# A change to a kernel

A Trainium2 kernel in raw Bass. Each change is traced through the code before it is run; then its result is given, and at the end why.

## The inputs

The reference program's inputs, by name, type and shape:

~~~text
x: float32 [16, 128, 128]
ctx_1024: float32 [16, 128, 128]
L0_xattn_Wq: float32 [128, 128]
L0_xattn_bq: float32 [128]
L0_xattn_Wk: float32 [128, 128]
L0_xattn_bk: float32 [128]
L0_xattn_Wv: float32 [128, 128]
L0_xattn_bv: float32 [128]
L0_xattn_Wo: float32 [128, 128]
L0_xattn_bo: float32 [128]
L0_ffn_Wr: float32 [128, 16]
L0_ffn_Wg: float32 [16, 128, 64]
L0_ffn_Wu: float32 [16, 128, 64]
L0_ffn_Wd: float32 [16, 64, 128]
L0_ffn_Sg: float32 [128, 128]
L0_ffn_Su: float32 [128, 128]
L0_ffn_Sd: float32 [128, 128]
~~~

## The kernel

This version passes the check below. Parts that the changes do not touch are left out, as marked.

~~~python
from contextlib import ExitStack
import numpy as np
import concourse.bass as bass
from concourse import mybir
F32 = mybir.dt.float32
F32R = mybir.dt.float32r
F16 = mybir.dt.float16
BF16 = mybir.dt.bfloat16
ALU = mybir.AluOpType
ACT = mybir.ActivationFunctionType
AX_X = mybir.AxisListType.X
P = 128
H, DH = 16, 8
HG = 4
NHG = H // HG
NB = 2
T = NB * P
E, FE = 16, 64
NCH = E * FE // P + 1
SHARED = NCH - 1
EPS = 1e-5
BIAS_A = 1000.0
BIAS_SCALE = 16384.0
SPLIT_SLOPES = 7
SMALL_SLOPES = 4
SROWS = 4 * DH
ZROWS = 96
AROWS = ZROWS + 2
def at_start(i):
    return isinstance(i, int) and i == 0
# ... lines 31 to 37 left out
def xattn_moe_kernel(nc, x, ctxT, wqkvoT, bqk, bv, bo, wgT, wuT, wd, wr, c_ident, c_dist, out):
    NG = x.shape[1] // NB
# ... lines 40 to 44 left out
    with stack:
        def sb(name, shape, dt=F32):
            return stack.enter_context(nc.sbuf_tensor(name, shape, dt))
        def psum(name, shape):
            return stack.enter_context(nc.psum_tensor(name, shape, F32))
        def sem(name):
            return stack.enter_context(nc.semaphore(name))
        x_all = sb("x_all", [P, NG * NB, P])
        x1_all = sb("x1_all", [P, NG * NB, P])
        wT = sb("wT", [P, 4, P])
        bqk_sb = sb("bqk_sb", [P, 2])
# ... lines 56 to 64 left out
        slope_lo = sb("slope_lo", [P, SPLIT_SLOPES, P], F16)
        slope_small = sb("slope_small", [P, SMALL_SLOPES, P], BF16)
        neg_half, eps_sb = sb("neg_half", [P, NB]), sb("eps_sb", [P, NB])
        ctx_g = sb("ctx_g", [P, T])
        stats1, mv1 = sb("stats1", [P, NB, 6]), sb("mv1", [P, NB, 2])
        ve1, rstd1 = sb("ve1", [P, NB]), sb("rstd1", [P, NB])
        xn, xnT = sb("xn", [P, NB, P]), sb("xnT", [P, T])
        qk_hi, qk_lo = sb("qk_hi", [P, 2, T], F16), sb("qk_lo", [P, 2, T], F16)
        qs, ks = sb("qs", [AROWS, H, T], F16), sb("ks", [AROWS, H, T], F16)
        v_aug = sb("v_aug", [P, NB, 2, 4, 32])
        nmax = sb("nmax", [P, NB, H])
        nsplit = sb("nsplit", [P, NB, 2, H], F16)
# ... lines 77 to 94 left out
        th, tg = sb("th", [P, 2, T]), sb("tg", [P, 2, T])
        hid = sb("hid", [P, NCH, T])
        y = sb("y", [P, NB, P])
        carrier = sb("carrier", [P, 1])
        cw_dram = nc.dram_tensor("cw_dram", [NG, E, T], F32, kind="Internal").ap()
        ps_s = [psum("ps_s0", [P, 512]), psum("ps_s1", [P, 512])]
        ps_st = [psum("ps_st0", [P, 512]), psum("ps_st1", [P, 512])]
        ps_pv = psum("ps_pv", [P, 512])
        ps_up = [psum("ps_up0", [P, 2, T]), psum("ps_up1", [P, 2, T])]
        ps_m = psum("ps_m", [P, 512])
        ps_nm = ps_s[0][0:2 * H, 0:P // 2].bitcast(F16)
        ps_qk, ps_v = ps_s[0], ps_s[1][:, 0:T]
        ps_x2T, ps_cwT, ps_dn = ps_m[:, 0:T], ps_m[0:E, 0:T], ps_m[:, 0:T]
        ps_lg, ps_xT = ps_m[:, T:T + NB * E], ps_m[:, T:2 * T]
        ps_aT, ps_o = ps_pv[:, 0:P], ps_pv[:, P:2 * P]
        s_x, s_wqkvo, s_small, s_const, s_wexp = (sem(n) for n in ("s_x", "s_wqkvo", "s_small", "s_const", "s_wexp"))
        s_ctx, s_stack, s_cwd, s_crep, s_out = (sem(n) for n in ("s_ctx", "s_stack", "s_cwd", "s_crep", "s_out"))
        s_nm = [sem("s_nm0"), sem("s_nm1")]
        pool_setup, dve_setup, act_setup = sem("pool_setup"), sem("dve_setup"), sem("act_setup")
        xT_mm, qk_mm, v_mm, s_mm, nm_mm, st_mm, pv_mm, pvT_mm, aT_mm, o_mm, x2T_mm, lg_mm, cwT_mm, up_mm, dn_mm = (
            sem(n) for n in ("xT_mm", "qk_mm", "v_mm", "s_mm", "nm_mm", "st_mm", "pv_mm", "pvT_mm", "aT_mm", "o_mm",
                             "x2T_mm", "lg_mm", "cwT_mm", "up_mm", "dn_mm"))
        xT_sb, qkhi_sb, nm_sb, exp_sb, pvev_sb, aT_sb, x2hi_sb, lexp_sb, cwT_sb, tanh_sb = (
            sem(n) for n in ("xT_sb", "qkhi_sb", "nm_sb", "exp_sb", "pvev_sb", "aT_sb", "x2hi_sb", "lexp_sb", "cwT_sb",
                             "tanh_sb"))
        st1_sb, mv1_sb, xn_sb, qklo_sb, v_sb, max_sb, nh_sb, ns_sb, rden_sb, attn_sb, x1_sb, st2_sb, mv2_sb, x2n_sb = (
            sem(n) for n in ("st1_sb", "mv1_sb", "xn_sb", "qklo_sb", "v_sb", "max_sb", "nh_sb", "ns_sb", "rden_sb",
                             "attn_sb", "x1_sb", "st2_sb", "mv2_sb", "x2n_sb"))
        x2lo_sb, lmax_sb, lsh_sb, route_sb, cw_sb, tg_sb, hid_sb, y_sb = (
            sem(n) for n in ("x2lo_sb", "lmax_sb", "lsh_sb", "route_sb", "cw_sb", "tg_sb", "hid_sb", "y_sb"))
        ve1_sb, rstd1_sb, xb_sb, ve2_sb, rstd2_sb, hc_sb = (
            sem(n) for n in ("ve1_sb", "rstd1_sb", "xb_sb", "ve2_sb", "rstd2_sb", "hc_sb"))
        own = sem("pool_own")
        stack_pads = sem("stack_pads")
        ROUTE = 6
        def run_steps(eng, step):
            step(None, None, 0)
            step(None, 0, 1)
            step(0, 1, 2)
            with eng.Fori(1, NG - 2) as k:
                step(k, k + 1, k + 2)
            step(NG - 2, NG - 1, None)
            step(NG - 1, None, None)
        block = stack.enter_context(nc.Block())
        @block.sync
        def _(sp):
            def load_ctx(p):
                if not at_start(p):
                    sp.wait_ge(v_mm, p)
                sp.dma_start(ctx_g[:], ctxT[:, bass.ds(p * T, T)]).then_inc(s_ctx, 16)
            def stacks(p):
                if not at_start(p):
                    sp.wait_ge(st_mm, 2 * NHG * p)
                sp.wait_ge(qkhi_sb, 2 * p + 2)
                sp.wait_ge(qklo_sb, 2 * p + 2)
                if at_start(p):
                    sp.wait_ge(stack_pads, 3)
                for t, (a, b) in enumerate(((qk_hi, qk_hi), (qk_hi, qk_lo), (qk_lo, qk_hi), (qk_lo, qk_lo))):
                    sp.dma_start(qs[DH * t:DH * (t + 1), :, :], a[:, 0, :]).then_inc(s_stack, 16)
                    sp.dma_start(ks[DH * t:DH * (t + 1), :, :], b[:, 1, :]).then_inc(s_stack, 16)
            def shift_rows(a, b):
                sp.wait_ge(nm_sb, 2 * a + b + 1)
                sp.dma_start(qs[ZROWS:AROWS, :, b * P:(b + 1) * P], nmT[:, b, :]).then_inc(s_nm[b], 16)
            def spread_weights(f):
                sp.wait_ge(cwT_sb, f + 1)
# ... lines 160 to 166 left out
            def store(f):
                sp.wait_ge(y_sb, f + 1)
                sp.dma_start(out[:, bass.ds(f * NB, NB), :], y[:]).then_inc(s_out, 16)
            def step(f, a, p):
                if p is not None:
                    load_ctx(p)
                if a is not None:
                    shift_rows(a, 0)
                if f is not None:
                    spread_weights(f)
                if a is not None:
                    shift_rows(a, 1)
                if p is not None:
                    stacks(p)
                if f is not None:
                    store(f)
            sp.dma_start(x_all[:, 0:NB, :], x[:, 0:NB, :]).then_inc(s_x, 16)
            sp.dma_start(ident[:], c_ident).then_inc(s_const, 16)
            sp.dma_start(wT[:], wqkvoT).then_inc(s_wqkvo, 16)
            sp.dma_start(bqk_sb[:], bqk).then_inc(s_wqkvo, 16)
            sp.dma_start(dist16[:], c_dist).then_inc(s_const, 16)
            sp.dma_start(bv_rep[:], bass.AP(bv.tensor, 0, [[0, P], [1, P]])).then_inc(s_small, 16)
            sp.dma_start(bo_rep[:], bass.AP(bo.tensor, 0, [[0, P], [1, P]])).then_inc(s_small, 16)
            step(None, None, 0)
            sp.wait_ge(s_x, 16)
            sp.dma_start(x_all[:, NB:, :], x[:, NB:, :]).then_inc(s_x, 16)
            sp.dma_start(wg_sb[:], wgT).then_inc(s_wexp, 16)
            sp.dma_start(wu_sb[:], wuT).then_inc(s_wexp, 16)
            sp.dma_start(wr_sb[:], wr).then_inc(s_wexp, 16)
            sp.dma_start(wd_sb[:], wd).then_inc(s_wexp, 16)
            step(None, 0, 1)
            step(0, 1, 2)
            with sp.Fori(1, NG - 2) as k:
                step(k, k + 1, k + 2)
            step(NG - 2, NG - 1, None)
            step(NG - 1, None, None)
            sp.wait_ge(s_out, 16 * NG)
        @block.tensor
        def _(pe):
            mm = nc.tensor.matmul
            def project_x(p):
                pe.wait_ge(xn_sb, p + 1)
                if at_start(p):
                    pe.wait_ge(s_const, 32)
                for b in range(NB):
                    last = nc.tensor.transpose(ps_xT[:, b * P:(b + 1) * P], xn[:, b, :], ident[:])
                last.then_inc(xT_mm, 1)
            def project_qk(p):
                pe.wait_ge(xT_sb, p + 1)
                pe.wait_ge(s_ctx, 16 * p + 16)
                if at_start(p):
                    pe.wait_ge(dve_setup, 2)
                    pe.wait_ge(s_wqkvo, 32)
                else:
                    pe.wait_ge(max_sb, 2 * NHG * p - 1)
                    pe.wait_ge(nm_sb, 2 * p)
                mm(ps_qk[:, 0:T], wT[:, 0, :], xnT[:], start=True, stop=True)
                mm(ps_qk[:, T:2 * T], wT[:, 1, :], ctx_g[:], start=True, stop=True).then_inc(qk_mm, 1)
            def project_v(p):
                if not at_start(p):
                    pe.wait_ge(max_sb, 2 * NHG * p)
                for b in range(NB):
                    last = mm(ps_v[:, b * P:(b + 1) * P], ctx_g[:, b * P:(b + 1) * P], wT[:, 2, :], start=True, stop=True)
                last.then_inc(v_mm, 1)
            def scores(a, b, g):
                bank, n = ps_s[g % 2], 2 * NHG * a + NHG * b + g
                if b == 0 and g == 0:
                    pe.wait_ge(s_stack, 128 * a + 128)
                    if at_start(a):
                        pe.wait_ge(own, 8)
                        pe.wait_ge(stack_pads, 3)
                elif b == 0 and g == 1:
                    pe.wait_ge(v_sb, a + 1)
                else:
                    pe.wait_ge(max_sb, n - 1)
                    if b == 1 and g == 0:
                        pe.wait_ge(nm_sb, 2 * a + 1)
                if g == 0:
                    mm(bank[:], dist16[:], slope_hi[:, 0:HG, :], start=True, stop=False, skip_group_check=True)
# ... lines 246 to 250 left out
            def shift_T(a, b):
                pe.wait_ge(ns_sb, 2 * a + b + 1)
                nc.tensor.transpose(ps_nm, nsplit[:, b, :, :].rearrange("p s h -> p (s h)"), ident16[:]).then_inc(nm_mm, 1)
            def scores_T(a, b, g):
                bank = ps_st[g % 2]
                if at_start(a) and b == 0:
                    if g >= 2:
                        pe.wait_ge(exp_sb, g - 1)
                else:
                    pe.wait_ge(exp_sb, 2 * NHG * a + NHG * b + g - 1)
                if g == 0:
                    pe.wait_ge(s_nm[b], 16 * a + 16)
# ... lines 263 to 281 left out
            def weigh_values(a, b):
                pe.wait_ge(exp_sb, 2 * NHG * a + NHG * (b + 1))
                if b == 0:
                    pe.wait_ge(v_sb, a + 1)
                if not (at_start(a) and b == 0):
                    pe.wait_ge(x1_sb, 2 * a + b)
                for r in range(2):
                    n = (3, 1)[r]
                    for c in range(4):
                        h = 3 * c if r == 0 else 12 + c
                        last = mm(ps_pv[32 * c:32 * c + 32, r * 3 * P:(r * 3 + n) * P], v_aug[:, b, r, c, :],
                                  probs[:, b, h * P:(h + n) * P], start=True, stop=True, skip_group_check=True)
                last.then_inc(pv_mm, 1)
            def values_T(a, b):
                pe.wait_ge(pvev_sb, 2 * a + b + 1)
                for l in range(4):
                    last = nc.tensor.transpose(ps_pv[:, l * P:(l + 1) * P], pv_sb[:, l * P:(l + 1) * P], ident[:])
                last.then_inc(pvT_mm, 1)
            def attention_T(a, b):
                pe.wait_ge(attn_sb, 2 * a + b + 1)
                nc.tensor.transpose(ps_aT, attn[:], ident[:]).then_inc(aT_mm, 1)
            def project_out(a, b):
                pe.wait_ge(aT_sb, 2 * a + b + 1)
                mm(ps_o, attnT[:], wT[:, 3, :], start=True, stop=True).then_inc(o_mm, 1)
# ... lines 306 to 322 left out
            def weights_T(f):
                pe.wait_ge(cw_sb, f + 1)
                for b in range(NB):
                    last = nc.tensor.transpose(ps_cwT[:, b * P:(b + 1) * P], cw[:, b, :], ident[:])
                last.then_inc(cwT_mm, 1)
            def up(f, c):
                if not (at_start(f) and c < 2):
                    pe.wait_ge(hid_sb, NCH * f + max(c - 1, 0))
                for k, (hi, lo) in enumerate(((wg_hi, wg_lo), (wu_hi, wu_lo))):
                    for n, (w, u) in enumerate(((lo, x2_hi), (hi, x2_lo), (hi, x2_hi))):
                        last = mm(ps_up[c % 2][:, k, :], w[:, c, :], u[:], start=(n == 0), stop=(n == 2))
                last.then_inc(up_mm, 1)
            def down(f, chunks):
                if chunks[0] == 0 and at_start(f):
                    pe.wait_ge(pool_setup, 1)
                for c in chunks:
                    if c == SHARED:
                        pe.wait_ge(hid_sb, NCH * f + NCH)
                    elif c % 2 == 0:
                        pe.wait_ge(hc_sb, (NCH - 1) // 2 * f + c // 2 + 1)
                    for b in range(NB):
                        last = mm(ps_dn[:, b * P:(b + 1) * P], hid[:, c, b * P:(b + 1) * P], wd_sb[:, c, :],
                                  start=(c == 0 and b == 0), stop=(c == SHARED), skip_group_check=True)
                if chunks[-1] == SHARED:
                    last.then_inc(dn_mm, 1)
            def step(f, a, p):
                fs, as_, ps = f is not None, a is not None, p is not None
                if as_:
                    scores(a, 0, 0)
                    scores(a, 0, 1)
                if fs: expert_in_T(f)
                if as_: scores(a, 0, 2)
                if fs: router(f)
                if as_: scores(a, 0, 3)
                if fs: up(f, 0)
                if as_: shift_T(a, 0)
                if fs:
                    up(f, 1)
                    up(f, 2)
                for g in range(NHG):
                    if as_:
                        scores_T(a, 0, g)
                        scores(a, 1, g)
                    if fs:
                        if g == 1: weights_T(f)
                        up(f, 3 + g)
                if as_: shift_T(a, 1)
                if ps: project_x(p)
                if as_: weigh_values(a, 0)
                if fs: up(f, 7)
                if ps:
                    project_qk(p)
                    project_v(p)
                if as_: values_T(a, 0)
                if fs: up(f, 8)
                if as_:
                    scores_T(a, 1, 0)
                    attention_T(a, 0)
                    scores_T(a, 1, 1)
                    project_out(a, 0)
                    scores_T(a, 1, 2)
                if fs: down(f, range(0, 2))
                if as_: scores_T(a, 1, 3)
                if fs: down(f, range(2, 6))
                if as_: weigh_values(a, 1)
                if fs: down(f, range(6, NCH))
                if as_:
                    values_T(a, 1)
                    attention_T(a, 1)
                    project_out(a, 1)
            run_steps(pe, step)
        @block.scalar
        def _(act):
            fn = nc.scalar.activation
            def x_T(p):
                act.wait_ge(xT_mm, p + 1)
                fn(xnT[:], ps_xT, ACT.Copy).then_inc(xT_sb, 1)
            def qk_high(p):
                act.wait_ge(qk_mm, p + 1)
                if at_start(p):
                    act.wait_ge(dve_setup, 2)
                else:
                    act.wait_ge(s_stack, 128 * p)
                for k in range(2):
                    fn(qk_hi[:, k, :], ps_qk[:, k * T:(k + 1) * T], ACT.Identity, bias=bqk_sb[:, k:k + 1]).then_inc(qkhi_sb, 1)
            def shift_copy(a, b):
                act.wait_ge(nm_mm, 2 * a + b + 1)
                if not at_start(a):
                    act.wait_ge(s_nm[b], 16 * a)
                fn(nmT[:, b, :], ps_nm, ACT.Copy).then_inc(nm_sb, 1)
            def exponential(a, b, g):
                act.wait_ge(st_mm, 2 * NHG * a + NHG * b + g + 1)
                if g == 0 and not at_start(a):
                    act.wait_ge(pv_mm, 2 * a + b - 1)
                fn(probs[:, b, g * HG * P:(g + 1) * HG * P], ps_st[g % 2][:], ACT.Exp).then_inc(exp_sb, 1)
            def values_copy(a, b):
                act.wait_ge(pv_mm, 2 * a + b + 1)
                if not (at_start(a) and b == 0):
                    act.wait_ge(pvT_mm, 2 * a + b)
                fn(pv_sb[:], ps_pv[:], ACT.Copy).then_inc(pvev_sb, 1)
            def attention_copy(a, b):
                act.wait_ge(aT_mm, 2 * a + b + 1)
                if not (at_start(a) and b == 0):
                    act.wait_ge(o_mm, 2 * a + b)
                fn(attnT[:], ps_aT, ACT.Copy).then_inc(aT_sb, 1)
            def x2_high(f):
                act.wait_ge(x2T_mm, f + 1)
                if not at_start(f):
                    act.wait_ge(up_mm, NCH * f)
                fn(x2_hi[:], ps_x2T, ACT.Copy).then_inc(x2hi_sb, 1)
            def router_exp(f):
# ... lines 434 to 436 left out
                fn(le[:], lsh[:], ACT.Exp).then_inc(lexp_sb, 1)
            def weights_copy(f):
                act.wait_ge(cwT_mm, f + 1)
                if not at_start(f):
                    act.wait_ge(s_cwd, 16 * f)
                fn(cwT[:], ps_cwT, ACT.Copy).then_inc(cwT_sb, 1)
            def tanh(f, c):
                act.wait_ge(up_mm, NCH * f + c + 1)
                if not (at_start(f) and c < 2):
                    act.wait_ge(tg_sb, NCH * f + max(c - 1, 0))
                fn(th[:, c % 2, :], ps_up[c % 2][:, 0, :], ACT.Tanh, scale=0.5).then_inc(tanh_sb, 1)
            def step(f, a, p):
                fs, as_, ps = f is not None, a is not None, p is not None
                if fs:
                    x2_high(f)
                    router_exp(f)
                    tanh(f, 0)
                if as_: shift_copy(a, 0)
# ... lines 455 to 457 left out
                for g in range(NHG):
                    if as_: exponential(a, 0, g)
                    if fs:
                        if g == 1: weights_copy(f)
                        tanh(f, 3 + g)
                if as_: shift_copy(a, 1)
                if ps: x_T(p)
                if as_: values_copy(a, 0)
                if fs: tanh(f, 7)
                if ps: qk_high(p)
                if fs: tanh(f, 8)
                if as_:
                    exponential(a, 1, 0)
                    attention_copy(a, 0)
                    for g in range(1, NHG):
                        exponential(a, 1, g)
                    values_copy(a, 1)
                    attention_copy(a, 1)
            nc.scalar.preload_act_table(ACT.Exp)
            step(None, None, 0)
            act.wait_ge(s_wexp, 64)
            fn(wg_hi[:], wg_sb[:], ACT.Copy).then_inc(act_setup, 1)
            fn(wu_hi[:], wu_sb[:], ACT.Copy).then_inc(act_setup, 1)
            fn(wr_hi[:], wr_sb[:], ACT.Copy).then_inc(act_setup, 1)
            step(None, 0, 1)
            step(0, 1, 2)
            with act.Fori(1, NG - 2) as k:
                step(k, k + 1, k + 2)
            step(NG - 2, NG - 1, None)
            step(NG - 1, None, None)
        @block.vector
        def _(dve):
            v = nc.vector
            def carry_wait():
                v.memset(carrier[:], 0.0)
            def norm1_stats(p):
                if at_start(p):
                    dve.wait_ge(s_x, 16)
# ... lines 496 to 505 left out
            def norm1(p):
                dve.wait_ge(rstd1_sb, p + 1)
                dve.wait_ge(mv1_sb, NB * p + NB)
                if not at_start(p):
                    dve.wait_ge(xT_mm, p)
                for b in range(NB):
                    last = v.tensor_scalar(xn[:, b, :], x_all[:, p * NB + b, :], mv1[:, b, 0:1], rstd1[:, b:b + 1],
                                           ALU.subtract, ALU.mult)
                last.then_inc(xn_sb, 1)
            def qk_low(p):
                dve.wait_ge(qkhi_sb, 2 * p + 2)
                if not at_start(p):
                    dve.wait_ge(s_stack, 128 * p)
                for k in range(2):
                    v.scalar_tensor_tensor(out=qk_lo[:, k, :], in0=ps_qk[:, k * T:(k + 1) * T], scalar=bqk_sb[:, k:k + 1],
                                           in1=qk_hi[:, k, :], op0=ALU.add, op1=ALU.subtract).then_inc(qklo_sb, 1)
            def values(p):
                dve.wait_ge(v_mm, p + 1)
                if not at_start(p):
                    dve.wait_ge(pv_mm, 2 * p)
                for b in range(NB):
                    for r, (h0, n) in enumerate(((0, 3), (12, 1))):
                        w = n * DH
                        src = ps_v[:, b * P + h0 * DH:b * P + h0 * DH + 4 * w].rearrange("p (c w) -> p c w", c=4)
                        bias = bv_rep[:, h0 * DH:h0 * DH + 4 * w].rearrange("p (c w) -> p c w", c=4)
                        last = v.tensor_tensor(v_aug[:, b, r, :, 0:w], src, bias, ALU.add)
                last.then_inc(v_sb, 1)
            def row_max(a, b, g):
                dve.wait_ge(s_mm, 2 * NHG * a + NHG * b + g + 1)
                v.tensor_reduce(nmax[:, b, HG * g:HG * g + HG], ps_s[g % 2][:].rearrange("p (h j) -> p h j", h=HG), AX_X, ALU.max,
                                negate=True).then_inc(max_sb, 1)
            def split_max(a, b):
                dve.wait_ge(max_sb, 2 * NHG * a + NHG * (b + 1))
                if not at_start(a):
                    dve.wait_ge(nm_mm, 2 * a + b - 1)
                v.tensor_copy(nsplit[:, b, 0, :], nmax[:, b, :]).then_inc(nh_sb, 1)
                dve.wait_ge(nh_sb, 2 * a + b + 1)
                v.tensor_tensor(nsplit[:, b, 1, :], nmax[:, b, :], nsplit[:, b, 0, :], ALU.subtract).then_inc(ns_sb, 1)
# ... lines 544 to 556 left out
            def residual1(a, b):
                dve.wait_ge(o_mm, 2 * a + b + 1)
                dve.wait_ge(xb_sb, a + 1)
                v.tensor_tensor(x1_all[:, a * NB + b, :], ps_o, xb[:, b, :], ALU.add).then_inc(x1_sb, 1)
# ... lines 561 to 585 left out
            def router_shift(f):
                dve.wait_ge(lg_mm, f + 1)
                lg = ps_lg.rearrange("p (b e) -> p b e", b=NB)
                if not at_start(f):
                    dve.wait_ge(lexp_sb, f)
                v.tensor_reduce(lmax[:], lg, AX_X, ALU.max).then_inc(lmax_sb, 1)
                dve.wait_ge(lmax_sb, f + 1)
                v.tensor_tensor(lsh[:], lg, lmax[:].unsqueeze(2).to_broadcast([P, NB, E]), ALU.subtract).then_inc(lsh_sb, 1)
# ... lines 594 to 615 left out
            def gate(f, c):
                dve.wait_ge(tanh_sb, NCH * f + c + 1)
                v.scalar_tensor_tensor(out=tg[:, c % 2, :], in0=th[:, c % 2, :], scalar=1.0, in1=ps_up[c % 2][:, 0, :],
                                       op0=ALU.add, op1=ALU.mult).then_inc(tg_sb, 1)
                dve.wait_ge(tg_sb, NCH * f + c + 1)
                if c == 0 and not at_start(f):
                    dve.wait_ge(dn_mm, f)
                v.tensor_tensor(hid[:, c, :], tg[:, c % 2, :], ps_up[c % 2][:, 1, :], ALU.mult).then_inc(hid_sb, 1)
            def residual2(f):
                dve.wait_ge(dn_mm, f + 1)
                if not at_start(f):
                    dve.wait_ge(s_out, 16 * f)
                v.tensor_tensor(y[:], ps_dn.rearrange("p (b d) -> p b d", b=NB), x1_all[:, bass.ds(f * NB, NB), :],
                                ALU.add).then_inc(y_sb, 1)
            def step(f, a, p):
                fs, as_, ps = f is not None, a is not None, p is not None
                if as_:
                    row_max(a, 0, 0)
                    row_max(a, 0, 1)
                if fs: x2_low(f)
                if as_: row_max(a, 0, 2)
                if fs: router_shift(f)
                if as_:
                    row_max(a, 0, 3)
                    split_max(a, 0)
                if fs:
                    gate(f, 0)
                    route(f)
                if ps: norm1_stats(p)
                if fs:
                    gate(f, 1)
                    gate(f, 2)
                for g in range(NHG):
                    if as_: row_max(a, 1, g)
                    if ps and g == 1: norm1(p)
                    if as_ and g == NHG - 1: split_max(a, 1)
                    if fs: gate(f, 3 + g)
                if fs: gate(f, 7)
                if as_: normalise(a, 0)
                if ps: qk_low(p)
                if fs: gate(f, 8)
                if as_:
                    residual1(a, 0)
                if ps: values(p)
                if as_:
                    normalise(a, 1)
                    residual1(a, 1)
                    norm2_stats(a)
                if fs: residual2(f)
                if as_: norm2(a)
            v.memset(qs[0:ZROWS, :, :].bitcast(F32), 0.0).then_inc(stack_pads, 1)
            v.memset(ks[0:ZROWS, :, :].bitcast(F32), 0.0).then_inc(stack_pads, 1)
            v.memset(ks[ZROWS:AROWS, :, :], 1.0).then_inc(stack_pads, 1)
            dve.wait_ge(s_wqkvo, 32)
            v.tensor_scalar(wT[:, 0, :], wT[:, 0, :], q_scale, None, ALU.mult).then_inc(dve_setup, 1)
            v.tensor_scalar(bqk_sb[:, 0:1], bqk_sb[:, 0:1], q_scale, None, ALU.mult).then_inc(dve_setup, 1)
            step(None, None, 0)
            dve.wait_ge(act_setup, 3)
            v.tensor_tensor(wg_lo[:], wg_sb[:], wg_hi[:].bitcast(F32), ALU.subtract).then_inc(dve_setup, 1)
            v.tensor_tensor(wu_lo[:], wu_sb[:], wu_hi[:].bitcast(F32), ALU.subtract).then_inc(dve_setup, 1)
            v.tensor_tensor(wr_lo[:], wr_sb[:], wr_hi[:].bitcast(F32), ALU.subtract).then_inc(dve_setup, 1)
            step(None, 0, 1)
            step(0, 1, 2)
            with dve.Fori(1, NG - 2) as k:
                step(k, k + 1, k + 2)
            step(NG - 2, NG - 1, None)
            step(NG - 1, None, None)
        @block.gpsimd
        def _(pool):
            g = nc.gpsimd
            def inverse_deviation(i, mv, mv_sb, ve, ve_sb, rstd, rstd_sb, used):
                pool.wait_ge(mv_sb, NB * i + NB)
                g.tensor_tensor(ve[:], mv[:, :, 1], eps_sb[:], ALU.add).then_inc(ve_sb, 1)
                pool.wait_ge(ve_sb, i + 1)
                if not at_start(i):
                    pool.wait_ge(used, i)
                g.tensor_tensor(rstd[:], ve[:], neg_half[:], ALU.pow).then_inc(rstd_sb, 1)
            def add_bo(a):
                if at_start(a):
                    pool.wait_ge(s_small, 32)
                    pool.wait_ge(s_x, 32)
                else:
                    pool.wait_ge(x1_sb, 2 * a)
                for b in range(NB):
                    last = g.tensor_tensor(xb[:, b, :], x_all[:, a * NB + b, :], bo_rep[:], ALU.add)
                last.then_inc(xb_sb, 1)
            def weigh_experts(f, pair):
                if pair == 0:
                    pool.wait_ge(s_crep, 32 * f + 32)
                pool.wait_ge(hid_sb, NCH * f + 2 * pair + 2)
                h2, c2 = hid[:, 2 * pair:2 * pair + 2, :], crep[:, 2 * pair:2 * pair + 2, :]
                g.tensor_tensor(h2, h2, c2, ALU.mult).then_inc(hc_sb, 1)
            def step(f, a, p):
                if p is not None:
                    inverse_deviation(p, mv1, mv1_sb, ve1, ve1_sb, rstd1, rstd1_sb, xn_sb)
                if a is not None:
                    add_bo(a)
                if f is not None:
                    for pair in range((NCH - 1) // 2):
                        weigh_experts(f, pair)
                if a is not None:
                    inverse_deviation(a, mv2, mv2_sb, ve2, ve2_sb, rstd2, rstd2_sb, x2n_sb)
            g.memset(neg_half[:], -0.5).then_inc(own, 1)
            g.memset(eps_sb[:], EPS).then_inc(own, 1)
            g.memset(v_aug[:], 1.0).then_inc(own, 1)
            g.memset(pr[:, :, E:], -1.0).then_inc(own, 1)
            g.memset(drop8[:], -1.0).then_inc(own, 1)
            pool.wait_ge(own, 5)
            g.memset(v_aug[:, :, 1, :, DH:3 * DH], 0.0).then_inc(own, 1)
            pool.wait_ge(s_const, 32)
            g.tensor_copy(ident16[:], ident[:]).then_inc(own, 1)
            pool.wait_ge(own, 7)
            step(None, None, 0)
            for h in range(SPLIT_SLOPES):
                g.tensor_scalar(slope_hi[:, h, :], ident[:], float(m_hi[h]), None, ALU.mult)
            for h in range(SPLIT_SLOPES):
# ... lines 732 to 734 left out
            last.then_inc(own, 1)
            pool.wait_ge(s_wexp, 64)
            g.tensor_scalar(wd_sb[:], wd_sb[:], 0.5, None, ALU.mult).then_inc(pool_setup, 1)
            step(None, 0, 1)
            step(0, 1, 2)
            with pool.Fori(1, NG - 2) as k:
                step(k, k + 1, k + 2)
            step(NG - 2, NG - 1, None)
            step(NG - 1, None, None)
def kernel(x, ctx_1024, L0_xattn_Wq, L0_xattn_bq, L0_xattn_Wk, L0_xattn_bk, L0_xattn_Wv, L0_xattn_bv, L0_xattn_Wo,
           L0_xattn_bo, L0_ffn_Wr, L0_ffn_Wg, L0_ffn_Wu, L0_ffn_Wd, L0_ffn_Sg, L0_ffn_Su, L0_ffn_Sd):
    import numpy as np
# ... lines 747 to 753 left out
    B = x.shape[0]
# ... lines 755 to 771 left out
    aps = {n: nc.dram_tensor(f"in_{n}", a.shape, mybir.dt.from_np(a.dtype), kind="ExternalInput").ap()
           for n, a in arrays.items()}
    out = nc.dram_tensor("out_y", (P, B, P), F32, kind="ExternalOutput").ap()
# ... lines 775 to 778 left out
~~~

## The check

Each version is built for the chip and then run in the instruction-level simulator with its race detector on. The run must end, and the outputs must be finite and agree with the reference within bounds. A version can fail by a data race, a semaphore race, a deadlock, NaN or inf, wrong values, a read of memory that it has not written, or a refusal by the build. The simulator fills memory that was never written with NaN and refuses most reads of bytes that still belong to an earlier tile. The race detector takes semaphore waits and drains, with what follows from them, as order. Queue order serves between TensorE's matmuls and transposes, except in the row-tile case below; on another engine it does not order a compute instruction's write after an earlier compute instruction's read, whatever the distance. It also counts as data races, when nothing orders them, two engines on one PSUM bank and 32-partition quadrant, reads included; two matmuls from different row tiles of one tiling mode into one bank and quadrant; and two Pool instructions in which different Q7 cores both read or both write the same 16 partitions, the cores being counted from each operand's start partition. A wait on an engine's compute instruction covers its earlier compute instructions. Most reads of SBUF or PSUM bytes last written under another tensor's name are refused, padding included.

## Change 1, to the kernel above

~~~diff
--- before.py
+++ after.py
@@ -65,12 +65,13 @@
         slope_lo = sb("slope_lo", [P, SPLIT_SLOPES, P], F16)
         slope_small = sb("slope_small", [P, SMALL_SLOPES, P], BF16)
         neg_half, eps_sb = sb("neg_half", [P, NB]), sb("eps_sb", [P, NB])
-        ctx_g = sb("ctx_g", [P, T])
+        ctx_all = sb("ctx_all", [P, NG * T])
         stats1, mv1 = sb("stats1", [P, NB, 6]), sb("mv1", [P, NB, 2])
         ve1, rstd1 = sb("ve1", [P, NB]), sb("rstd1", [P, NB])
         xn, xnT = sb("xn", [P, NB, P]), sb("xnT", [P, T])
-        qk_hi, qk_lo = sb("qk_hi", [P, 2, T], F16), sb("qk_lo", [P, 2, T], F16)
-        qs, ks = sb("qs", [AROWS, H, T], F16), sb("ks", [AROWS, H, T], F16)
+        qk_parts = sb("qk_parts", [P, 4, 2, T], F16)
+        stacks_sb = sb("stacks_sb", [AROWS, H, 2, T], F16)
+        qs, ks = stacks_sb[:, :, 0], stacks_sb[:, :, 1]
         v_aug = sb("v_aug", [P, NB, 2, 4, 32])
         nmax = sb("nmax", [P, NB, H])
         nsplit = sb("nsplit", [P, NB, 2, H], F16)
@@ -103,7 +104,7 @@
         ps_up = [psum("ps_up0", [P, 2, T]), psum("ps_up1", [P, 2, T])]
         ps_m = psum("ps_m", [P, 512])
         ps_nm = ps_s[0][0:2 * H, 0:P // 2].bitcast(F16)
-        ps_qk, ps_v = ps_s[0], ps_s[1][:, 0:T]
+        ps_qk, ps_v = ps_st[0], ps_s[1][:, 0:T]
         ps_x2T, ps_cwT, ps_dn = ps_m[:, 0:T], ps_m[0:E, 0:T], ps_m[:, 0:T]
         ps_lg, ps_xT = ps_m[:, T:T + NB * E], ps_m[:, T:2 * T]
         ps_aT, ps_o = ps_pv[:, 0:P], ps_pv[:, P:2 * P]
@@ -122,36 +123,30 @@
                              "attn_sb", "x1_sb", "st2_sb", "mv2_sb", "x2n_sb"))
         x2lo_sb, lmax_sb, lsh_sb, route_sb, cw_sb, tg_sb, hid_sb, y_sb = (
             sem(n) for n in ("x2lo_sb", "lmax_sb", "lsh_sb", "route_sb", "cw_sb", "tg_sb", "hid_sb", "y_sb"))
-        ve1_sb, rstd1_sb, xb_sb, ve2_sb, rstd2_sb, hc_sb = (
-            sem(n) for n in ("ve1_sb", "rstd1_sb", "xb_sb", "ve2_sb", "rstd2_sb", "hc_sb"))
+        ve1_sb, rstd1_sb, xb_sb, ve2_sb, rstd2_sb, hc_sb, pairs_sb = (
+            sem(n) for n in ("ve1_sb", "rstd1_sb", "xb_sb", "ve2_sb", "rstd2_sb", "hc_sb", "pairs_sb"))
         own = sem("pool_own")
         stack_pads = sem("stack_pads")
         ROUTE = 6
         def run_steps(eng, step):
-            step(None, None, 0)
-            step(None, 0, 1)
-            step(0, 1, 2)
-            with eng.Fori(1, NG - 2) as k:
-                step(k, k + 1, k + 2)
-            step(NG - 2, NG - 1, None)
-            step(NG - 1, None, None)
+            step(0, 1, 2, 3)
+            with eng.Fori(1, NG - 3) as k:
+                step(k, k + 1, k + 2, k + 3)
+            step(NG - 3, NG - 2, NG - 1, None)
+            step(NG - 2, NG - 1, None, None)
+            step(NG - 1, None, None, None)
         block = stack.enter_context(nc.Block())
         @block.sync
         def _(sp):
-            def load_ctx(p):
-                if not at_start(p):
-                    sp.wait_ge(v_mm, p)
-                sp.dma_start(ctx_g[:], ctxT[:, bass.ds(p * T, T)]).then_inc(s_ctx, 16)
             def stacks(p):
                 if not at_start(p):
                     sp.wait_ge(st_mm, 2 * NHG * p)
-                sp.wait_ge(qkhi_sb, 2 * p + 2)
-                sp.wait_ge(qklo_sb, 2 * p + 2)
+                sp.wait_ge(pairs_sb, 3 * p + 3)
                 if at_start(p):
                     sp.wait_ge(stack_pads, 3)
-                for t, (a, b) in enumerate(((qk_hi, qk_hi), (qk_hi, qk_lo), (qk_lo, qk_hi), (qk_lo, qk_lo))):
-                    sp.dma_start(qs[DH * t:DH * (t + 1), :, :], a[:, 0, :]).then_inc(s_stack, 16)
-                    sp.dma_start(ks[DH * t:DH * (t + 1), :, :], b[:, 1, :]).then_inc(s_stack, 16)
+                for t in range(4):
+                    sp.dma_start(stacks_sb[DH * t:DH * (t + 1)].rearrange("d h k t -> d h (k t)"),
+                                 qk_parts[:, t].rearrange("p k t -> p (k t)")).then_inc(s_stack, 16)
             def shift_rows(a, b):
                 sp.wait_ge(nm_sb, 2 * a + b + 1)
                 sp.dma_start(qs[ZROWS:AROWS, :, b * P:(b + 1) * P], nmT[:, b, :]).then_inc(s_nm[b], 16)
@@ -167,9 +162,7 @@
             def store(f):
                 sp.wait_ge(y_sb, f + 1)
                 sp.dma_start(out[:, bass.ds(f * NB, NB), :], y[:]).then_inc(s_out, 16)
-            def step(f, a, p):
-                if p is not None:
-                    load_ctx(p)
+            def step(f, a, p, q):
                 if a is not None:
                     shift_rows(a, 0)
                 if f is not None:
@@ -184,22 +177,21 @@
             sp.dma_start(ident[:], c_ident).then_inc(s_const, 16)
             sp.dma_start(wT[:], wqkvoT).then_inc(s_wqkvo, 16)
             sp.dma_start(bqk_sb[:], bqk).then_inc(s_wqkvo, 16)
+            sp.dma_start(ctx_all[:, 0:T], ctxT[:, 0:T]).then_inc(s_ctx, 16)
             sp.dma_start(dist16[:], c_dist).then_inc(s_const, 16)
             sp.dma_start(bv_rep[:], bass.AP(bv.tensor, 0, [[0, P], [1, P]])).then_inc(s_small, 16)
             sp.dma_start(bo_rep[:], bass.AP(bo.tensor, 0, [[0, P], [1, P]])).then_inc(s_small, 16)
-            step(None, None, 0)
+            step(None, None, 0, 1)
             sp.wait_ge(s_x, 16)
             sp.dma_start(x_all[:, NB:, :], x[:, NB:, :]).then_inc(s_x, 16)
+            sp.wait_ge(s_ctx, 16)
+            sp.dma_start(ctx_all[:, T:], ctxT[:, T:]).then_inc(s_ctx, 16)
             sp.dma_start(wg_sb[:], wgT).then_inc(s_wexp, 16)
             sp.dma_start(wu_sb[:], wuT).then_inc(s_wexp, 16)
             sp.dma_start(wr_sb[:], wr).then_inc(s_wexp, 16)
             sp.dma_start(wd_sb[:], wd).then_inc(s_wexp, 16)
-            step(None, 0, 1)
-            step(0, 1, 2)
-            with sp.Fori(1, NG - 2) as k:
-                step(k, k + 1, k + 2)
-            step(NG - 2, NG - 1, None)
-            step(NG - 1, None, None)
+            step(None, 0, 1, 2)
+            run_steps(sp, step)
             sp.wait_ge(s_out, 16 * NG)
         @block.tensor
         def _(pe):
@@ -213,25 +205,24 @@
                 last.then_inc(xT_mm, 1)
             def project_qk(p):
                 pe.wait_ge(xT_sb, p + 1)
-                pe.wait_ge(s_ctx, 16 * p + 16)
                 if at_start(p):
+                    pe.wait_ge(s_ctx, 16)
                     pe.wait_ge(dve_setup, 2)
                     pe.wait_ge(s_wqkvo, 32)
-                else:
-                    pe.wait_ge(max_sb, 2 * NHG * p - 1)
-                    pe.wait_ge(nm_sb, 2 * p)
+                elif isinstance(p, int) and p == 1:
+                    pe.wait_ge(s_ctx, 32)
                 mm(ps_qk[:, 0:T], wT[:, 0, :], xnT[:], start=True, stop=True)
-                mm(ps_qk[:, T:2 * T], wT[:, 1, :], ctx_g[:], start=True, stop=True).then_inc(qk_mm, 1)
+                mm(ps_qk[:, T:2 * T], wT[:, 1, :], ctx_all[:, bass.ds(p * T, T)], start=True, stop=True).then_inc(qk_mm, 1)
             def project_v(p):
                 if not at_start(p):
                     pe.wait_ge(max_sb, 2 * NHG * p)
                 for b in range(NB):
-                    last = mm(ps_v[:, b * P:(b + 1) * P], ctx_g[:, b * P:(b + 1) * P], wT[:, 2, :], start=True, stop=True)
+                    last = mm(ps_v[:, b * P:(b + 1) * P], ctx_all[:, bass.ds(p * T + b * P, P)], wT[:, 2, :], start=True, stop=True)
                 last.then_inc(v_mm, 1)
             def scores(a, b, g):
                 bank, n = ps_s[g % 2], 2 * NHG * a + NHG * b + g
                 if b == 0 and g == 0:
-                    pe.wait_ge(s_stack, 128 * a + 128)
+                    pe.wait_ge(s_stack, 64 * a + 64)
                     if at_start(a):
                         pe.wait_ge(own, 8)
                         pe.wait_ge(stack_pads, 3)
@@ -251,8 +242,10 @@
             def shift_T(a, b):
                 pe.wait_ge(ns_sb, 2 * a + b + 1)
                 nc.tensor.transpose(ps_nm, nsplit[:, b, :, :].rearrange("p s h -> p (s h)"), ident16[:]).then_inc(nm_mm, 1)
-            def scores_T(a, b, g):
+            def scores_T(a, b, g, p=None):
                 bank = ps_st[g % 2]
+                if p is not None:
+                    pe.wait_ge(qklo_sb, 2 * p + 2)
                 if at_start(a) and b == 0:
                     if g >= 2:
                         pe.wait_ge(exp_sb, g - 1)
@@ -345,34 +338,32 @@
                                   start=(c == 0 and b == 0), stop=(c == SHARED), skip_group_check=True)
                 if chunks[-1] == SHARED:
                     last.then_inc(dn_mm, 1)
-            def step(f, a, p):
-                fs, as_, ps = f is not None, a is not None, p is not None
+            def step(f, a, p, q):
+                fs, as_, ps, qs_ = f is not None, a is not None, p is not None, q is not None
                 if as_:
                     scores(a, 0, 0)
                     scores(a, 0, 1)
+                if ps: project_qk(p)
                 if fs: expert_in_T(f)
                 if as_: scores(a, 0, 2)
                 if fs: router(f)
                 if as_: scores(a, 0, 3)
-                if fs: up(f, 0)
+                if fs:
+                    up(f, 0)
+                    up(f, 1)
                 if as_: shift_T(a, 0)
-                if fs:
-                    up(f, 1)
-                    up(f, 2)
+                if fs: up(f, 2)
                 for g in range(NHG):
                     if as_:
-                        scores_T(a, 0, g)
+                        scores_T(a, 0, g, p if g == 0 else None)
                         scores(a, 1, g)
                     if fs:
-                        if g == 1: weights_T(f)
+                        if g == 0: weights_T(f)
                         up(f, 3 + g)
                 if as_: shift_T(a, 1)
-                if ps: project_x(p)
+                if qs_: project_x(q)
                 if as_: weigh_values(a, 0)
                 if fs: up(f, 7)
-                if ps:
-                    project_qk(p)
-                    project_v(p)
                 if as_: values_T(a, 0)
                 if fs: up(f, 8)
                 if as_:
@@ -381,15 +372,21 @@
                     scores_T(a, 1, 1)
                     project_out(a, 0)
                     scores_T(a, 1, 2)
-                if fs: down(f, range(0, 2))
+                if fs: down(f, range(0, 1))
                 if as_: scores_T(a, 1, 3)
-                if fs: down(f, range(2, 6))
+                if ps: project_v(p)
+                if fs: down(f, range(1, 2))
                 if as_: weigh_values(a, 1)
-                if fs: down(f, range(6, NCH))
-                if as_:
-                    values_T(a, 1)
-                    attention_T(a, 1)
-                    project_out(a, 1)
+                if fs: down(f, range(2, 4))
+                if as_: values_T(a, 1)
+                if fs: down(f, range(4, 6))
+                if as_: attention_T(a, 1)
+                if fs: down(f, range(6, 7))
+                if as_: project_out(a, 1)
+                if fs: down(f, range(7, NCH))
+            step(None, None, None, 0)
+            step(None, None, 0, 1)
+            step(None, 0, 1, 2)
             run_steps(pe, step)
         @block.scalar
         def _(act):
@@ -402,9 +399,9 @@
                 if at_start(p):
                     act.wait_ge(dve_setup, 2)
                 else:
-                    act.wait_ge(s_stack, 128 * p)
+                    act.wait_ge(s_stack, 64 * p)
                 for k in range(2):
-                    fn(qk_hi[:, k, :], ps_qk[:, k * T:(k + 1) * T], ACT.Identity, bias=bqk_sb[:, k:k + 1]).then_inc(qkhi_sb, 1)
+                    fn(qk_parts[:, 0, k, :], ps_qk[:, k * T:(k + 1) * T], ACT.Identity, bias=bqk_sb[:, k:k + 1]).then_inc(qkhi_sb, 1)
             def shift_copy(a, b):
                 act.wait_ge(nm_mm, 2 * a + b + 1)
                 if not at_start(a):
@@ -445,10 +442,11 @@
                 if not (at_start(f) and c < 2):
                     act.wait_ge(tg_sb, NCH * f + max(c - 1, 0))
                 fn(th[:, c % 2, :], ps_up[c % 2][:, 0, :], ACT.Tanh, scale=0.5).then_inc(tanh_sb, 1)
-            def step(f, a, p):
-                fs, as_, ps = f is not None, a is not None, p is not None
+            def step(f, a, p, q):
+                fs, as_, ps, qs_ = f is not None, a is not None, p is not None, q is not None
+                if fs: x2_high(f)
+                if ps: qk_high(p)
                 if fs:
-                    x2_high(f)
                     router_exp(f)
                     tanh(f, 0)
                 if as_: shift_copy(a, 0)
@@ -458,14 +456,14 @@
                 for g in range(NHG):
                     if as_: exponential(a, 0, g)
                     if fs:
-                        if g == 1: weights_copy(f)
+                        if g == 0: weights_copy(f)
                         tanh(f, 3 + g)
                 if as_: shift_copy(a, 1)
-                if ps: x_T(p)
+                if qs_: x_T(q)
                 if as_: values_copy(a, 0)
-                if fs: tanh(f, 7)
-                if ps: qk_high(p)
-                if fs: tanh(f, 8)
+                if fs:
+                    tanh(f, 7)
+                    tanh(f, 8)
                 if as_:
                     exponential(a, 1, 0)
                     attention_copy(a, 0)
@@ -474,17 +472,14 @@
                     values_copy(a, 1)
                     attention_copy(a, 1)
             nc.scalar.preload_act_table(ACT.Exp)
-            step(None, None, 0)
+            step(None, None, None, 0)
+            step(None, None, 0, 1)
             act.wait_ge(s_wexp, 64)
             fn(wg_hi[:], wg_sb[:], ACT.Copy).then_inc(act_setup, 1)
             fn(wu_hi[:], wu_sb[:], ACT.Copy).then_inc(act_setup, 1)
             fn(wr_hi[:], wr_sb[:], ACT.Copy).then_inc(act_setup, 1)
-            step(None, 0, 1)
-            step(0, 1, 2)
-            with act.Fori(1, NG - 2) as k:
-                step(k, k + 1, k + 2)
-            step(NG - 2, NG - 1, None)
-            step(NG - 1, None, None)
+            step(None, 0, 1, 2)
+            run_steps(act, step)
         @block.vector
         def _(dve):
             v = nc.vector
@@ -515,10 +510,10 @@
             def qk_low(p):
                 dve.wait_ge(qkhi_sb, 2 * p + 2)
                 if not at_start(p):
-                    dve.wait_ge(s_stack, 128 * p)
+                    dve.wait_ge(s_stack, 64 * p)
                 for k in range(2):
-                    v.scalar_tensor_tensor(out=qk_lo[:, k, :], in0=ps_qk[:, k * T:(k + 1) * T], scalar=bqk_sb[:, k:k + 1],
-                                           in1=qk_hi[:, k, :], op0=ALU.add, op1=ALU.subtract).then_inc(qklo_sb, 1)
+                    v.scalar_tensor_tensor(out=qk_parts[:, 1, k, :], in0=ps_qk[:, k * T:(k + 1) * T], scalar=bqk_sb[:, k:k + 1],
+                                           in1=qk_parts[:, 0, k, :], op0=ALU.add, op1=ALU.subtract).then_inc(qklo_sb, 1)
             def values(p):
                 dve.wait_ge(v_mm, p + 1)
                 if not at_start(p):
@@ -627,59 +622,55 @@
                     dve.wait_ge(s_out, 16 * f)
                 v.tensor_tensor(y[:], ps_dn.rearrange("p (b d) -> p b d", b=NB), x1_all[:, bass.ds(f * NB, NB), :],
                                 ALU.add).then_inc(y_sb, 1)
-            def step(f, a, p):
-                fs, as_, ps = f is not None, a is not None, p is not None
+            def step(f, a, p, q):
+                fs, as_, ps, qs_ = f is not None, a is not None, p is not None, q is not None
                 if as_:
                     row_max(a, 0, 0)
                     row_max(a, 0, 1)
                 if fs: x2_low(f)
-                if as_: row_max(a, 0, 2)
-                if fs: router_shift(f)
                 if as_:
+                    row_max(a, 0, 2)
                     row_max(a, 0, 3)
                     split_max(a, 0)
+                if fs: router_shift(f)
+                if ps: qk_low(p)
                 if fs:
                     gate(f, 0)
                     route(f)
-                if ps: norm1_stats(p)
+                if qs_: norm1_stats(q)
                 if fs:
                     gate(f, 1)
                     gate(f, 2)
                 for g in range(NHG):
                     if as_: row_max(a, 1, g)
-                    if ps and g == 1: norm1(p)
+                    if qs_ and g == 1: norm1(q)
                     if as_ and g == NHG - 1: split_max(a, 1)
                     if fs: gate(f, 3 + g)
                 if fs: gate(f, 7)
                 if as_: normalise(a, 0)
-                if ps: qk_low(p)
                 if fs: gate(f, 8)
-                if as_:
-                    residual1(a, 0)
+                if as_: residual1(a, 0)
+                if as_: normalise(a, 1)
                 if ps: values(p)
                 if as_:
-                    normalise(a, 1)
                     residual1(a, 1)
                     norm2_stats(a)
                 if fs: residual2(f)
                 if as_: norm2(a)
-            v.memset(qs[0:ZROWS, :, :].bitcast(F32), 0.0).then_inc(stack_pads, 1)
-            v.memset(ks[0:ZROWS, :, :].bitcast(F32), 0.0).then_inc(stack_pads, 1)
+            v.memset(stacks_sb[0:ZROWS, 0:H // 2].bitcast(F32), 0.0).then_inc(stack_pads, 1)
+            v.memset(stacks_sb[0:ZROWS, H // 2:].bitcast(F32), 0.0).then_inc(stack_pads, 1)
             v.memset(ks[ZROWS:AROWS, :, :], 1.0).then_inc(stack_pads, 1)
             dve.wait_ge(s_wqkvo, 32)
             v.tensor_scalar(wT[:, 0, :], wT[:, 0, :], q_scale, None, ALU.mult).then_inc(dve_setup, 1)
             v.tensor_scalar(bqk_sb[:, 0:1], bqk_sb[:, 0:1], q_scale, None, ALU.mult).then_inc(dve_setup, 1)
-            step(None, None, 0)
+            step(None, None, None, 0)
+            step(None, None, 0, 1)
             dve.wait_ge(act_setup, 3)
             v.tensor_tensor(wg_lo[:], wg_sb[:], wg_hi[:].bitcast(F32), ALU.subtract).then_inc(dve_setup, 1)
             v.tensor_tensor(wu_lo[:], wu_sb[:], wu_hi[:].bitcast(F32), ALU.subtract).then_inc(dve_setup, 1)
             v.tensor_tensor(wr_lo[:], wr_sb[:], wr_hi[:].bitcast(F32), ALU.subtract).then_inc(dve_setup, 1)
-            step(None, 0, 1)
-            step(0, 1, 2)
-            with dve.Fori(1, NG - 2) as k:
-                step(k, k + 1, k + 2)
-            step(NG - 2, NG - 1, None)
-            step(NG - 1, None, None)
+            step(None, 0, 1, 2)
+            run_steps(dve, step)
         @block.gpsimd
         def _(pool):
             g = nc.gpsimd
@@ -699,17 +690,27 @@
                 for b in range(NB):
                     last = g.tensor_tensor(xb[:, b, :], x_all[:, a * NB + b, :], bo_rep[:], ALU.add)
                 last.then_inc(xb_sb, 1)
+            def pair_parts(p):
+                pool.wait_ge(qkhi_sb, 2 * p + 2)
+                pool.wait_ge(qklo_sb, 2 * p + 2)
+                if not at_start(p):
+                    pool.wait_ge(s_stack, 64 * p)
+                g.tensor_copy(qk_parts[:, 2:4, 1, :], qk_parts[:, 0:2, 1, :]).then_inc(pairs_sb, 1)
+                for i in range(2):
+                    g.tensor_copy(qk_parts[:, 2 + i, 0, :], qk_parts[:, 1 - i, 0, :]).then_inc(pairs_sb, 1)
             def weigh_experts(f, pair):
                 if pair == 0:
                     pool.wait_ge(s_crep, 32 * f + 32)
                 pool.wait_ge(hid_sb, NCH * f + 2 * pair + 2)
                 h2, c2 = hid[:, 2 * pair:2 * pair + 2, :], crep[:, 2 * pair:2 * pair + 2, :]
                 g.tensor_tensor(h2, h2, c2, ALU.mult).then_inc(hc_sb, 1)
-            def step(f, a, p):
-                if p is not None:
-                    inverse_deviation(p, mv1, mv1_sb, ve1, ve1_sb, rstd1, rstd1_sb, xn_sb)
+            def step(f, a, p, q):
+                if q is not None:
+                    inverse_deviation(q, mv1, mv1_sb, ve1, ve1_sb, rstd1, rstd1_sb, xn_sb)
                 if a is not None:
                     add_bo(a)
+                if p is not None:
+                    pair_parts(p)
                 if f is not None:
                     for pair in range((NCH - 1) // 2):
                         weigh_experts(f, pair)
@@ -725,7 +726,8 @@
             pool.wait_ge(s_const, 32)
             g.tensor_copy(ident16[:], ident[:]).then_inc(own, 1)
             pool.wait_ge(own, 7)
-            step(None, None, 0)
+            step(None, None, None, 0)
+            step(None, None, 0, 1)
             for h in range(SPLIT_SLOPES):
                 g.tensor_scalar(slope_hi[:, h, :], ident[:], float(m_hi[h]), None, ALU.mult)
             for h in range(SPLIT_SLOPES):
@@ -735,12 +737,8 @@
             last.then_inc(own, 1)
             pool.wait_ge(s_wexp, 64)
             g.tensor_scalar(wd_sb[:], wd_sb[:], 0.5, None, ALU.mult).then_inc(pool_setup, 1)
-            step(None, 0, 1)
-            step(0, 1, 2)
-            with pool.Fori(1, NG - 2) as k:
-                step(k, k + 1, k + 2)
-            step(NG - 2, NG - 1, None)
-            step(NG - 1, None, None)
+            step(None, 0, 1, 2)
+            run_steps(pool, step)
 def kernel(x, ctx_1024, L0_xattn_Wq, L0_xattn_bq, L0_xattn_Wk, L0_xattn_bk, L0_xattn_Wv, L0_xattn_bv, L0_xattn_Wo,
            L0_xattn_bo, L0_ffn_Wr, L0_ffn_Wg, L0_ffn_Wu, L0_ffn_Wd, L0_ffn_Sg, L0_ffn_Su, L0_ffn_Sd):
     import numpy as np
~~~

### Trace

1. The diff, in its order.
- Buffers: `ctx_g` becomes `ctx_all` [P, NG*T]. `qk_hi`/`qk_lo` become `qk_parts` [P,4,2,T]. `qs`, `ks` become views of `stacks_sb`.
- `ps_qk` moves from bank `ps_s[0]` to `ps_st[0]`.
- New semaphore `pairs_sb`. `run_steps` now has four arguments.
- SP: `load_ctx` goes; `stacks` waits on `pairs_sb` and issues 4 DMAs (64 per group) instead of 8 (128). `ctx_all` is loaded in two parts. The prologue is `step(None, None, 0, 1)`, then `x_all[:, NB:]`, the rest of the context and the weights.
- PE: `project_qk` loses the `max_sb` and `nm_sb` waits; `scores_T` gains a `qklo_sb` wait; projections and down chunks are reordered.
- ACT, DVE: `qk_high`/`qk_low` move earlier; `x_T`, `norm1_stats`, `norm1` now serve `q`.
- Pool: `inverse_deviation(q, ...)` first, then `add_bo(a)`, then the new `pair_parts(p)`.

2. Is `ps_st[0]` free when `project_qk(p)` writes it? With a = p-1, the previous readers are the exponentials of group a-1, the last on this bank being (a-1,1,2). Earlier on PE, `weigh_values(a-1, 1)` waited `exp_sb` ≥ 8(a-1)+8, which covers all eight. For p = 1 the old reader is group 0's own projection: `scores(0,0,0)` waits `s_stack` ≥ 64, which follows `pairs_sb` ≥ 3, and that follows `qkhi_sb` ≥ 2 and `qklo_sb` ≥ 2. So the removed waits guarded the old bank and the new one is covered.

3. Does `scores_T(a,0,0)` overwrite the projection too early? `pe.wait_ge(qklo_sb, 2 * p + 2)` waits for DVE's two reads, and `qk_low` itself waited `qkhi_sb` ≥ 2p+2, so ACT's reads are also complete. In the tail p is None and nothing was projected. ACT and DVE reading the bank are kept apart by that same `qkhi_sb` wait.

4. Stack counts. Group p adds 4×16 = 64. `scores(a,0,0)` waits 64a+64: 64 for a = 0, 128 for a = 1, 64·NG for the last. `qk_high`, `qk_low` and `pair_parts` wait 64p before overwriting `qk_parts`, which is all of groups 0..p-1. `stacks` waits `pairs_sb` ≥ 3p+3, and `pair_parts` adds three increments. The counts agree.

5. Are the pairs right? The old order was q: hi, hi, lo, lo and k: hi, lo, hi, lo. In `qk_parts`, slot 0 is (q hi, k hi) and slot 1 is (q lo, k lo). The first copy puts k hi, k lo into slots 2, 3. The loop puts q lo into slot 2 and q hi into slot 3. The four products hi·hi, lo·lo, lo·hi, hi·lo all appear once, in another row order, which a sum over rows does not mind. Each copy touches the same partitions in and out, in SBUF only, so it is legal on Pool. The DMA takes 8 heads × 16 from 128 partitions in the same flat order as before, each with 2T contiguous elements.

6. Initial writes of `stacks_sb`. Two memsets cover rows 0..95, heads 0..7 and 8..15, both k halves; the third writes ones in the ks rows 96..97; `shift_rows` writes the qs rows. `stacks(0)` waits `stack_pads` ≥ 3. All bytes are written before use.

7. Context. The first part needs `s_ctx` ≥ 16, the second 32, waited at p = 1 on PE. The second DMA is issued only after `sp.wait_ge(s_ctx, 16)`, so the increments are not mixed. Its issue point comes after the prologue's `step(None, None, 0, 1)` on SP. What must that step wait for?

8. SP's prologue by hand, p = 0, with f and a None: only `stacks(0)` runs. It stops at `sp.wait_ge(pairs_sb, 3)`. Behind it on the same queue stand `sp.wait_ge(s_x, 16)` and `sp.dma_start(x_all[:, NB:, :], x[:, NB:, :])`. Until `pairs_sb` reaches 3, only `x_all[:, 0:NB, :]` has been asked for, and `s_x` can reach only 16. SP is the only printed loader of that buffer.

9. Who raises `pairs_sb`? Only Pool's `pair_parts(0)`. Pool runs `step(None, None, None, 0)`, which needs `mv1_sb` ≥ 2·0+2 = 2, given by `norm1_stats(0)` from the first x block. Then `step(None, None, 0, 1)`: q = 1, so the first call is `inverse_deviation(1, mv1, mv1_sb, ...)`, with `pool.wait_ge(mv_sb, NB * i + NB)` = 4. `pair_parts(0)` comes after it in program order, so the Pool sequencer cannot reach it before `mv1_sb` is 4.

10. Who takes `mv1_sb` from 2 to 4? DVE's `norm1_stats(1)`. DVE in `step(None, None, 0, 1)` does `qk_low(0)`, then `norm1_stats(1)`. `qk_low(0)` can finish: PE's `project_qk(0)` needs `xT_sb` 1, `s_ctx` 16 and setup, all available. `norm1_stats(1)` takes statistics of group 1, whose x is `x_all[:, 2:4, :]`, inside the part not yet loaded.

11. Does `norm1_stats(1)` wait for that load? The printed head is `if at_start(p): dve.wait_ge(s_x, 16)`; its continuation is left out. In the passing version the same function ran for p = 1 in `step(None, 0, 1)`. The DVE waits printed before it there (`act_setup` ≥ 3, which follows `s_wexp` 64, and the score maxima) do not wait on `s_x` itself. `add_bo(0)` waits `s_x` 32, but on Pool, and nothing DVE did before that read depended on it in the printed lines. A wait reaching `s_x` 32 there, in the unseen lines, is likely, and the diff does not alter them.

12. Why did the old order work? Old SP ran `stacks(0)` on `qkhi_sb` and `qklo_sb` only, Pool was not involved, and group 1's norm came a step later, after the second x load was issued. Both have changed: group 1's norm is a step ahead of its stacks, and Pool's pair copies stand behind its deviation.

13. The ring: SP at `pairs_sb` ≥ 3 → Pool at `mv1_sb` ≥ 4 → DVE in `norm1_stats(1)` at `s_x` for the second load → that load, behind SP's wait. No other instruction raises any of these. PE then stops in `project_x(1)` on `xn_sb` ≥ 2, and ACT on `xT_mm` ≥ 2. This holds on every schedule. Were the unseen wait absent, DVE would instead read x bytes that no DMA had written; the version fails in that case also, only under another name.

14. Remaining places, briefly. `values(p)` moves after `normalise(a,1)`; it waits `v_mm` ≥ p+1 and `pv_mm` ≥ 2p, the latter met by `weigh_values(a,1)`. `project_v(p)` waits `max_sb` ≥ 8p, all row maxima of group a, before writing `ps_s[1]`. `weights_T` and `weights_copy` both move to g == 0; `route` and its neighbours are partly left out. None of these comes before the ring.

15. Weighing. The ring in step 13 is met in the prologue, before any output, and on every schedule, if its one unseen link, a wait on `s_x` in `norm1_stats`, is there, which is likely. The forecast is a hang: SP, Pool and DVE wait on each other for ever.

Verdict before the run: it deadlocks (chance of passing: 4 in 100).

### Result

The version was refused by the build.

~~~text
AssertionError: a register-held lhsT / LDWEIGHTS address is not supported with float32 operands
  line 390, in _: run_steps(pe, step)
  line 134, in run_steps: step(k, k + 1, k + 2, k + 3)
  line 377, in step: if ps: project_v(p)
  line 220, in project_v: last = mm(ps_v[:, b * P:(b + 1) * P], ctx_all[:, bass.ds(p * T + b * P, P)], wT[:, 2, :], start=True, stop=True)
~~~

## Trying a fix

The build refuses a float32 LDWEIGHTS address held in a register. Line 220, reached through `run_steps`, is `project_v`: inside `Fori`, `p` is `k + 2`, so the second operand, the stationary `ctx_all[:, bass.ds(p * T + b * P, P)]`, has such an address. The change set this off by replacing the fixed `ctx_g` slices. `project_qk` takes `ctx_all` as its moving operand, stands earlier in the step and was built. A repair can give `project_v` a fixed address. DVE can copy the group's slice in `qk_low`: its `qkhi_sb` wait implies `qk_mm`, which covers the context load and the older `project_v`. PE then waits on `qklo_sb`. No other printed stationary operand is indexed by a group. The ring of steps 8 to 13 stands behind the refusal, likely real through an unseen `s_x` wait, so the rest of `x_all` is loaded before `stacks(0)`.

~~~diff
--- before.py
+++ after.py
@@ -67,4 +67,5 @@
         neg_half, eps_sb = sb("neg_half", [P, NB]), sb("eps_sb", [P, NB])
         ctx_all = sb("ctx_all", [P, NG * T])
+        ctx_g = sb("ctx_g", [P, T])
         stats1, mv1 = sb("stats1", [P, NB, 6]), sb("mv1", [P, NB, 2])
         ve1, rstd1 = sb("ve1", [P, NB]), sb("rstd1", [P, NB])
@@ -182,7 +183,7 @@
             sp.dma_start(bv_rep[:], bass.AP(bv.tensor, 0, [[0, P], [1, P]])).then_inc(s_small, 16)
             sp.dma_start(bo_rep[:], bass.AP(bo.tensor, 0, [[0, P], [1, P]])).then_inc(s_small, 16)
-            step(None, None, 0, 1)
             sp.wait_ge(s_x, 16)
             sp.dma_start(x_all[:, NB:, :], x[:, NB:, :]).then_inc(s_x, 16)
+            step(None, None, 0, 1)
             sp.wait_ge(s_ctx, 16)
             sp.dma_start(ctx_all[:, T:], ctxT[:, T:]).then_inc(s_ctx, 16)
@@ -215,8 +216,9 @@
                 mm(ps_qk[:, T:2 * T], wT[:, 1, :], ctx_all[:, bass.ds(p * T, T)], start=True, stop=True).then_inc(qk_mm, 1)
             def project_v(p):
+                pe.wait_ge(qklo_sb, 2 * p + 2)
                 if not at_start(p):
                     pe.wait_ge(max_sb, 2 * NHG * p)
                 for b in range(NB):
-                    last = mm(ps_v[:, b * P:(b + 1) * P], ctx_all[:, bass.ds(p * T + b * P, P)], wT[:, 2, :], start=True, stop=True)
+                    last = mm(ps_v[:, b * P:(b + 1) * P], ctx_g[:, b * P:(b + 1) * P], wT[:, 2, :], start=True, stop=True)
                 last.then_inc(v_mm, 1)
             def scores(a, b, g):
@@ -510,4 +512,5 @@
             def qk_low(p):
                 dve.wait_ge(qkhi_sb, 2 * p + 2)
+                v.tensor_copy(ctx_g[:], ctx_all[:, bass.ds(p * T, T)])
                 if not at_start(p):
                     dve.wait_ge(s_stack, 64 * p)
~~~

`project_v` now reads fixed addresses, and `qklo_sb` at `2 * p + 2` covers the copy issued before both increments. The next copy follows `qk_mm`, hence the older `project_v`. With `x_all` requested first, `mv1_sb` can reach 4 and the ring opens. `ctx_g` adds 1 KiB per partition to a total that is not fully printed. The ACT, DVE and Pool code after the refusal has not been built in this form, and unseen waits may hide another fault; passing is more likely than not. Chance of passing: 70 in 100.

The patched version passed the check.

The pass confirms that the fixed `ctx_g` operand cures the refusal for the check; the patched version was not run on a chip. Moving the `x_all` load first opens the ring of step 13, but no run tested that hunk alone, and the ring still rests on a left-out wait in `norm1_stats`. The price is one more buffer and copy, a wait in `project_v`, and `stacks(0)` now standing behind the first `s_x` wait. `project_qk` still reads `ctx_all` directly.

## Why change 1 failed

The rule comes from the build's message: a float32 stationary operand may not have its address in a register. The first kernel was protected by `ctx_g`: `load_ctx` put the register offset into a DMA source, and the matmul read `ctx_g[:, b * P:(b + 1) * P]` at a fixed address. In the prologue and the first line of `run_steps`, p is a Python integer, so only the calls inside `Fori` meet the rule.

On a chip. The build refuses this version, so no program exists and nothing reaches a chip.

The trace in hindsight. Steps 7 and 14 missed the fault. Step 7 checked only the `s_ctx` counts for the context, and step 14 closed `project_v(p)` on `max_sb` and `ps_s[1]`. Neither asked whether the new operand was legal as a float32 `lhsT`. Step 14's last sentence, "None of these comes before the ring", is false: the refusal at `project_v` comes first. Step 1 gives `run_steps` four arguments where it is `step` that has them.

Step 15 ranked the ring first, but a refusal while building comes before any run. The ring of steps 8 to 13 was never run: the failing version did not build, and the patched version asks for the rest of `x_all` before `stacks(0)`. It looks likely from the printed waits, though part of `norm1_stats` is unprinted.

Step 5 names the shape wrongly: each DMA fills DH = 8 rows of H = 16 heads. Step 12 is loose: the old `stacks(0)` also waited for `stack_pads`, and Pool took part through `inverse_deviation(0, ...)`; the ring rests on neither point.

To carry over. When a per-group buffer becomes one large buffer indexed by a loop variable, check every matmul that reads it: a register-held offset was refused on a float32 stationary operand, while the same offset on the moving operand was accepted.
